# A change to a kernel

A Trainium2 kernel in raw Bass. Each change is traced through the code before it is run; then its result is given, and at the end why.

## The kernel

This version passes the check below. Parts that the changes do not touch are left out, as marked.

~~~python
from contextlib import ExitStack
import numpy as np
import concourse.bass as bass
from concourse import mybir
fp32 = mybir.dt.float32
fp32r = mybir.dt.float32r
ALU = mybir.AluOpType
ACT = mybir.ActivationFunctionType
AX = mybir.AxisListType.X
BATCH, SEQ, DIM = 64, 64, 256
ROWS = BATCH * SEQ
PART = 128
TILES = ROWS // PART
# ... lines 14 to 19 left out
        self.turn = k + c // 2
# ... lines 21 to 23 left out
def past(eng, sem, count):
    if not (isinstance(count, int) and count <= 0):
        eng.wait_ge(sem, count)
def hold(eng, sem, count, held):
    if not (isinstance(count, int) and count <= 0):
        eng.wait_ge(sem, count)
        if not isinstance(count, int):
# ... lines 31 to 37 stand in the diff
    def __init__(self):
        self.n = 0
    def one(self):
        self.n += 1
        return 1
class Router:
# ... lines 44 to 50 stand in the diff
        self.KC = DIM // PART
        self.pieces = max(GRP // 2, 1)
        self.router = sb("router", [PART, self.KC, EXPERTS])
        self.norm_w = sb("norm_w", [PART, self.KC]) if norm == "rms" else None
        self.tri, self.ones = sb("tri", [PART, PART]), sb("ones", [PART, PART])
        self.thr, self.order = sb("thr", [PART, TILES]), sb("order", [PART, 1])
# ... lines 57 to 62 stand in the diff
        self.wsum = sb("wsum", [PART, n])
        self.count, self.blocks_of = sb("count", [PART, EXPERTS]), sb("blocks_of", [PART, EXPERTS])
        self.run = [sb(f"run{i}", [PART, self.pad + EXPERTS]) for i in range(2)]
        self.base, self.ended, self.passed = sb("base", [PART, EXPERTS]), sb("ended", [PART, EXPERTS]), sb("passed", [PART, 1])
        self.kept, self.map_row = sb("kept", [PART, EXPERTS + n * EXPERTS]), sb("map_row", [1, self.blocks])
        self.slot = sb("slot", [PART, n, TOP], U32)[:] if slot is None else slot
        self.wk = sb("wk", [PART, n, TOP])[:] if wk is None else wk
        self.expert = sb("expert", [1, self.blocks], U32)[:] if expert is None else expert
# ... lines 71 to 76 stand in the diff
        self.passed_ready, self.map_ready, self.map_out = sem("passed"), sem("map"), sem("map_out")
        self.idx_ready, self.wk_ready, self.expert_ready = sem("idx"), sem("wk"), sem("expert")
        self.sent, self.saved = sem("sent"), sem("saved")
    def load(self, sp):
        c = self.c
        for dst, src in ((self.router, c[self.stage + "_router"]), (self.tri, c["moe_tri"]), (self.ones, c["moe_ones"]),
                         (self.thr, c["moe_thr"]), (self.order, c["moe_order"])):
            sp.dma_start(dst[:], src).then_inc(self.const_in, 16)
        if self.norm == "rms":
            sp.dma_start(self.norm_w[:], c[self.stage + "_norm_w"]).then_inc(self.const_in, 16)
# ... lines 87 to 92 left out
    def prepare(self, dve):
        dve.wait_ge(self.zeroed, 4)
        dve.wait_ge(self.const_in, 16 * (6 if self.norm == "rms" else 5))
        for k in range(self.KC if self.norm == "rms" else 0):
            dve.tensor_scalar(self.router[:, k, :], self.router[:, k, :], self.norm_w[:, k:k + 1], None, ALU.mult
                              ).then_inc(self.router_ready, 1)
    def spread(self, dve, g, row):
        stats, mv, var = self.stats, self.mv, self.var
        for t in range(self.GRP):
            dve.bn_stats(stats[:, t, :], row(self.GRP * g + t)).then_inc(self.stat, self.stat_ticks.one())
        dve.wait_ge(self.stat, self.stat_ticks.n)
        for t in range(self.GRP):
            dve.bn_aggr(mv[:, t, :], stats[:, t, :]).then_inc(self.stat, self.stat_ticks.one())
        dve.wait_ge(self.stat, self.stat_ticks.n)
        past(dve, self.rstd_ready, g)
        if self.norm == "layer":
            dve.tensor_scalar_add(var[:], mv[:, :, 1], EPS).then_inc(self.var_ready, 1)
        else:
            dve.tensor_tensor(var[:], mv[:, :, 0], mv[:, :, 0], ALU.mult).then_inc(self.stat, self.stat_ticks.one())
            dve.wait_ge(self.stat, self.stat_ticks.n)
            dve.tensor_tensor(var[:], var[:], mv[:, :, 1], ALU.add).then_inc(self.stat, self.stat_ticks.one())
            dve.wait_ge(self.stat, self.stat_ticks.n)
            dve.tensor_scalar_add(var[:], var[:], EPS).then_inc(self.var_ready, 1)
    def root(self, pool, g):
# ... lines 117 to 131 stand in the diff
            for k in range(self.KC):
                mm = pe.transpose(out[:, t * DIM + k * PART:t * DIM + (k + 1) * PART],
                                  self.rows[:, first + t, k * PART:(k + 1) * PART], ident)
        mm.then_inc(self.t_ready, 1)
    def keep_turned(self, act, n, src, ht):
        act.wait_ge(self.t_ready, n + 1)
        past(act, self.s_ready, n // self.pieces)
        act.activation(ht, src, ACT.Copy).then_inc(self.ht_ready, 1)
    def grade(self, pe, g, tiles, out, ht):
        if g == 0:
            pe.wait_ge(self.const_in, 16 * (6 if self.norm == "rms" else 5))
            past(pe, self.router_ready, self.KC if self.norm == "rms" else 0)
        pe.wait_ge(self.ht_ready, self.pieces * (g + 1))
        for t in range(tiles):
            for k in range(self.KC):
                mm = pe.matmul(out[:, t * self.EXPERTS:(t + 1) * self.EXPERTS], ht[:, t * DIM + k * PART:t * DIM + (k + 1) * PART],
                               self.router[:, k, :], start=(k == 0), stop=(k == self.KC - 1))
        mm.then_inc(self.s_ready, 1)
    def keep_scores(self, act, g, tiles, src):
        if g == 0:
            act.wait_ge(self.zeroed, 4)
        act.wait_ge(self.s_ready, g + 1)
        act.activation(self.score[:, g * tiles:(g + 1) * tiles, 0:self.EXPERTS],
                       src.rearrange("p (t e) -> p t e", t=tiles), ACT.Copy).then_inc(self.score_out, 1)
    def choose(self, dve, first, tiles, graded):
        s = slice(first, first + tiles)
        E, route, ticks, top8, TOP = self.EXPERTS, self.route, self.ticks, self.top8, self.TOP
        dve.wait_ge(self.score_out, graded)
        for t in range(first, first + tiles):
            dve.max(top8[:, t, :], self.score[:, t, 0:E]).then_inc(route, ticks.one())
        dve.wait_ge(route, ticks.n)
        dve.memset(top8[:, s, TOP:8], LOWEST).then_inc(route, ticks.one())
        dve.tensor_tensor(self.weight[:, s, :], self.score[:, s, 0:E], top8[:, s, 0:1].to_broadcast([PART, tiles, E]), ALU.subtract
                          ).then_inc(self.shifted, 1)
        dve.wait_ge(route, ticks.n)
        for t in range(first, first + tiles):
            dve.match_replace(self.left[:, t, :], top8[:, t, :], self.score[:, t, :], MARK).then_inc(route, ticks.one())
        dve.wait_ge(route, ticks.n)
        dve.tensor_tensor(self.picked[:, s, :], self.left[:, s, 0:E], self.score[:, s, 0:E], ALU.not_equal
                          ).then_inc(route, ticks.one())
    def tally(self, dve):
        dve.wait_ge(self.route, self.ticks.n)
        dve.tensor_reduce(self.count[:], self.picked[:].rearrange("p t e -> p e t"), AX, ALU.add).then_inc(self.count_ready, 1)
    def rank(self, pe, out):
        E, n = self.EXPERTS, self.n
        pe.wait_ge(self.count_ready, 1)
        pe.matmul(out[:, 0:E], self.ones[:], self.count[:], start=True, stop=True)
        ranks = out[:, E:E + n * E].rearrange("p (t e) -> p t e", e=E)
        mm = pe.matmul(ranks, self.tri[:], self.picked[:], start=True, stop=False)
        for t in range(n - 1):
            mm = pe.matmul(ranks[:, t + 1:, :], self.ones[:], self.picked[:, t:t + 1, :].to_broadcast([PART, n - 1 - t, E]),
                           start=False, stop=(t == n - 2))
        mm.then_inc(self.rank_ready, 1)
    def keep_ranks(self, act, src):
        act.wait_ge(self.rank_ready, 1)
        act.activation(self.kept[:], src[:, 0:self.EXPERTS * (self.n + 1)], ACT.Copy).then_inc(self.rank_out, 1)
    def place(self, dve):
        E, n, route, ticks, run, pad = self.EXPERTS, self.n, self.route, self.ticks, self.run, self.pad
# ... lines 190 to 219 left out
    def map_blocks(self, pe, out, ident):
        pe.wait_ge(self.passed_ready, 1)
        pe.matmul(out[0:1, 0:self.blocks], self.passed[:], ident[:, 0:self.blocks], start=True, stop=True).then_inc(self.map_ready, 1)
    def keep_map(self, act, src):
        act.wait_ge(self.map_ready, 1)
        act.activation(self.map_row[:], src[0:1, 0:self.blocks], ACT.Copy).then_inc(self.map_out, 1)
    def exps(self, act, stretches):
        act.wait_ge(self.shifted, stretches)
        act.activation(self.weight[:], self.weight[:], ACT.Exp).then_inc(self.exp_ready, 1)
    def weigh(self, dve):
        E, n, route, ticks, weight, wsum = self.EXPERTS, self.n, self.route, self.ticks, self.weight, self.wsum
# ... lines 231 to 251 left out
    def send(self, pool, first, last):
        to = self.c["moe_rows"][self.h]
        if first == 0:
            pool.wait_ge(self.idx_ready, 1)
        for n in range(first, min(last, self.n * self.TOP)):
            t, k = divmod(n, self.TOP)
            pool.indirect_dma_start(
                out=to, out_offset=bass.IndirectOffsetOnAxis(ap=self.slot[:, t, k:k + 1], axis=0),
                in_=self.rows[:, t, :], in_offset=None, bounds_check=self.blocks * PART - 1, oob_is_err=False
            ).then_inc(self.sent, 16)
# ... lines 262 to 266 left out
    def leave(self, sp):
        sp.wait_ge(self.idx_ready, 1)
        sp.dma_start(self.out[0], self.slot).then_inc(self.saved, 16)
        sp.wait_ge(self.wk_ready, self.TOP)
        sp.dma_start(self.out[1], self.wk).then_inc(self.saved, 16)
        sp.wait_ge(self.expert_ready, 1)
        sp.dma_start(self.out[2], self.expert).then_inc(self.saved, 16)
    def finish(self, sp):
        sp.wait_ge(self.saved, 48)
        sp.wait_ge(self.sent, 16 * self.n * self.TOP)
CLEAR = 768
CLEARS = (16, 11)
def stage_softmax_attention(nc, x_in, x_out, ctx, c):
# ... lines 280 to 286 stand in the diff
    with st:
        w_in = sb("w_in", [PART, 5, PART])
        w_out = sb("w_out", [PART, PART])
        cos_t, sin_t = sb("cos", [PART, 2 * T]), sb("sin", [PART, 2 * T])
        cols = sb("cols", [PART, 8])
        ident_f, ident = sb("ident_f", [PART, PART]), sb("ident", [PART, PART], fp32r)
        gate, shift = sb("gate", [PART, 1]), sb("shift", [PART, 1])
# ... lines 294 to 296 left out
        stats, mv = sb("stats", [PART, 6]), sb("mv", [PART, 2])
        var_eps, rstd = sb("var_eps", [PART, 1]), sb("rstd", [PART, 1])
# ... lines 299 to 309 left out
        rsum, on = sb("rsum", [PART, T]), sb("on", [PART, 2, T])
        y, xo = sb("y", [PART, 2, T]), sb("xo", [PART, KEEP, T])
        turned = sb("turned", [PART, T])
        route = Router(nc, st, "soft", "moe0", 0, c, 8, 2, "layer", 1)
        ps = lambda n, w: st.enter_context(nc.psum_tensor("soft_" + n, [PART, w], fp32))
# ... lines 315 to 319 left out
        const_in, zeroed, gate_ready, shift_ready = sem("const_in"), sem("zeroed"), sem("gate"), sem("shift")
        ident_ready, rep_init, bias_mm = sem("ident"), sem("rep_init"), sem("bias_mm")
        x_in_s, c_in_s = ([sem(f"{n}{i}") for i in range(RING // LOAD)] for n in ("x", "c"))
        stats_ready, var_ready, rstd_ready, xn_ready = sem("stats"), sem("var"), sem("rstd"), sem("xn")
# ... lines 324 to 331 left out
        y_ready, xo_ready = sem("y"), sem("xo")
# ... lines 333 to 338 left out
        routed = lambda n: 0 <= n < ROUTED
        RANK = ROUTED + 6
# ... lines 341 to 343 left out
        with nc.Block() as block:
# ... lines 345 to 349 left out
                def load(m):
                    past(sp, xo_ready, LOAD * (m - 3))
                    past(sp, v_ready, LOAD * (m - 3))
                    at = slice(LOAD * (m % 4), LOAD * (m % 4) + LOAD)
                    for buf, src, done in ((xt, x_in, x_in_s), (ct, ctx, c_in_s)):
                        sp.dma_start(buf[:, at, :], src[LOAD * m:LOAD * (m + 1)].rearrange("t p d -> p t d")
                                     ).then_inc(done[m % 4], 16)
# ... lines 357 to 393 left out
            def _(pool):
# ... lines 395 to 404 left out
                for i in every:
# ... lines 406 to 419 left out
                    if live(t):
                        pool.wait_ge(o_out, GROUPS * (t + 1))
# ... lines 422 to 428 left out
                    if live(n):
# ... lines 430 to 435 left out
                        pool.tensor_tensor(parts[:, n % 2, 0:4:2, :], roped[:].rearrange("p (n t) -> p n t", n=2),
                                           parts[:, n % 2, 1:4:2, :].bitcast(fp32), ALU.subtract).then_inc(lo_ready, 1)
                    if live(t):
# ... lines 439 to 449 stand in the diff
                act.wait_ge(zeroed, 6)
                act.activation(gate[:], cols[:, 6:7], ACT.Tanh).then_inc(gate_ready, 1)
                act.activation(rep[:].rearrange("p s g t -> p (s g) t"),
                               roped[:].unsqueeze(1).to_broadcast([PART, 4 * GROUPS, 2 * T]),
                               ACT.Identity, bias=cols[:, 5:6]).then_inc(rep_init, 1)
# ... lines 455 to 460 left out
                def keep(t, g):
                    if live(t):
                        act.wait_ge(pv_done, GROUPS * t + g + 1)
                        if g == 0:
                            past(act, pack_in[t % 2], PACK * (t // 2))
                        act.activation(o_raw[:, t % 2, g, :], p_o[g % 2][:, 0:T], ACT.Copy).then_inc(o_out, 1)
                for i in every:
# ... lines 468 to 481 left out
                    if live(n):
                        past(act, peak_in[n % 2], 64 * (n // 2))
                        act.activation(peak[0:HEADS, n % 2, :], p_x[0][0:HEADS, T:2 * T], ACT.Copy).then_inc(peak_ready, 1)
                    n = i + 3
                    if live(n):
                        past(act, pv_done, GROUPS * (n - 3))
                        act.activation(vaug[:, n % 4, :, :, 0:KC].rearrange("p c h k -> p (c h) k"),
                                       p_x[0][:, 0:T].rearrange("p (n k) -> p n k", k=KC), ACT.Copy).then_inc(vaug_ready, 1)
# ... lines 490 to 495 stand in the diff
                        route.keep_ranks(act, p_x[0])
                        route.exps(act, ROUTED // STRETCH)
                    if i == RANK + 1:
                        route.keep_map(act, p_x[0])
# ... lines 500 to 506 left out
                    if live(t):
                        act.wait_ge(wo_ready, t + 1)
                        if t == 0:
                            act.wait_ge(shift_ready, 1)
                        past(act, xo_ready, t - 1)
                        act.activation(y[:, t % 2, :], p_x[1][:, 0:T], ACT.Identity, bias=shift[:], scale=gate[:]
                                       ).then_inc(y_ready, 1)
            @block.vector
            def _(dve):
# ... lines 516 to 546 left out
                for i in every:
                    new = i + 5
                    maxima(i, 0)
                    if live(new):
# ... lines 551 to 556 left out
                        dve.tensor_scalar_add(var_eps[:], mv[:, 1:2], EPS).then_inc(var_ready, 1)
# ... lines 558 to 566 left out
                    if live(new):
                        dve.wait_ge(rstd_ready, new + 1)
                        past(dve, qkrot_ready, new - 1)
                        dve.tensor_scalar(xn[:, new % 2, :], xt[:, new % RING, :], mv[:, 0:1], rstd[:],
                                          ALU.subtract, ALU.mult).then_inc(xn_ready, 1)
# ... lines 572 to 578 stand in the diff
                    if i == RANK - 1:
                        route.tally(dve)
                    if i == RANK + 1:
                        route.place(dve)
# ... lines 583 to 590 left out
            def _(pe):
                pe.wait_ge(const_in, 16 * NCONST)
                pe.matmul(p_x[0][:, 0:8], w_out[:], cols[:], start=True, stop=True).then_inc(bias_mm, 1)
                pe.wait_ge(ident_ready, 1)
                pe.wait_ge(shift_ready, 1)
                def weigh(i, k):
                    if not live(i):
                        return
                    g, rows = pair(k)
                    if k == 0:
                        pe.wait_ge(peak_in[i % 2], 64 * (i // 2 + 1))
                    past(pe, prob_ready, PAIRS * i + k)
                    for sc in range(HALF):
                        at = T + sc * PART
                        for h, j in enumerate(rows):
                            of = slice(32 * j, 32 * j + SPLIT + 1)
                            mm = pe.matmul(p_b[:, (2 * h + sc) * T:(2 * h + sc + 1) * T],
                                           rep[of, i % 4, g, at:at + PART], rep[of, i % 4, g, 0:T], start=True, stop=True)
                    mm.then_inc(b_ready, 1)
                def score(i, at):
# ... lines 611 to 613 left out
                    g, rows = pair(k ^ 1)
# ... lines 615 to 714 left out
def _tables():
# ... lines 716 to 721 left out
    of = _rows() % 8
    return {"sa_cos": np.concatenate([cos8[of] * s, cos8[of]], 1).astype(f),
            "sa_sin": np.concatenate([sin8[of] * s, sin8[of]], 1).astype(f)}
def _layout_softmax_attention(a):
    f = np.float32
    perm = np.arange(64).reshape(8, 2, 4)[:, ::-1].reshape(64)
    rows = _rows()
# ... lines 729 to 744 left out
    cols[:, 7] = np.tile(bv, 2)[rows]
    return {"sa_w_in": w_in, "sa_w_out": w_out, "sa_cols": cols}
CHUNK = 512
CHUNKS = ROWS // CHUNK
# ... lines 749 to 755 stand in the diff
    PARTS = len(COUNT)
    FIRST = [sum(COUNT[:h]) for h in range(PARTS)]
    tiles_of = lambda h: range(FIRST[h], FIRST[h] + COUNT[h])
    NEW = COUNT[1]
    GRP = 4
    GROUPS = NEW // GRP
    BLOCKS = [moe_blocks(n, EXPERTS, TOP) for n in COUNT]
    START = [sum(BLOCKS[:h]) for h in range(PARTS)]
    ALL = sum(BLOCKS)
    part_of = lambda b: max(h for h in range(PARTS) if START[h] <= b)
    SLOTS = [n * PART for n in BLOCKS]
    W2 = 2 * HIDDEN
    RAWS = 2 if MC == 1 else 4
    st = ExitStack()
    sem = lambda n: nc.alloc_semaphore(f"{name}_{n}")
    xs_rows = c["moe_rows"]
    ys_rows = [nc.dram_tensor(f"{name}_ys_rows{h}", (SLOTS[h], DIM), fp32, kind="Internal").ap() for h in range(PARTS)]
    with st:
        def sb(n, s, d=fp32, of=st):
            return of.enter_context(nc.sbuf_tensor(f"{name}_{n}", s, d))
# ... lines 776 to 787 stand in the diff
        xd = sb("xd", [PART, SUMS, DIM])
        if 2 * TOP + SUMS < NEW:
            sb("gap", [PART, (NEW - 2 * TOP - SUMS) * DIM])
        sk = sb("sk", [PART, SUMS, DIM]) if norm == "rms" else None
        ident = sb("ident", [PART, PART])
        g_col, gate = sb("g_col", [PART, 1]), sb("gate", [PART, 1])
        wk, slot_id = sb("wk", [PART, TILES, TOP]), sb("slot_id", [PART, TILES, TOP], U32)
        expert_of = sb("expert_of", [1, ALL], U32)
        new = slice(FIRST[1], TILES)
        route = Router(nc, st, name, name, 1, c, EXPERTS, TOP, norm, GRP, slot_id[:, new, :], wk[:, new, :], expert_of[:, START[1]:], x_new)
        bank = lambda n: st.enter_context(nc.psum_tensor(f"{name}_{n}", [PART, CHUNK], fp32))
        p_t, p_gu, p_at, p_y = ([bank(f"{n}{i}") for i in range(2)] for n in ("pt", "pgu", "pat", "py"))
        const_in, gate_ready, table_in = sem("const_in"), sem("gate"), sem("table")
        x_in_s = [sem(f"x{g}") for g in range(GROUPS)]
        raw_in = [sem(f"raw{i}") for i in range(RAWS)]
        down_in, whi_ready, wlo_ready, gated = sem("down"), sem("whi"), sem("wlo"), sem("gated")
# ... lines 804 to 806 left out
        at_mm, at_ready, y_mm, y_ready = sem("at_mm"), sem("at"), sem("y_mm"), sem("y")
        ys_out = [sem(f"ys{i}") for i in range(3)]
        yg_in = [sem(f"yg{i}") for i in range(2)]
# ... lines 810 to 815 stand in the diff
        with nc.Block() as block:
            @block.sync
            def _(sp):
                def load_w(e):
                    past(sp, wlo_ready, e - RAWS + 1)
# ... lines 821 to 842 stand in the diff
                    if b == START[1]:
                        sp.wait_ge(route.sent, 16 * NEW * TOP)
                    past(sp, xt_mm, b - 2)
# ... lines 846 to 868 left out
                behind = [t for t in (combined_behind(b) for b in range(ALL)) if t is not None]
# ... lines 870 to 881 left out
            def _(pool):
# ... lines 883 to 898 left out
                pool.wait_ge(table_in, 48)
                pool.wait_ge(route.sent, 16 * NEW * TOP)
                fetch(0)
# ... lines 902 to 915 stand in the diff
                        act.activation(w_hi[:, e, :, :], raw[:, e % RAWS, :, :], ACT.Copy).then_inc(whi_ready, KC)
                    else:
# ... lines 918 to 932 stand in the diff
                        past(act, gu_mm, b + 1)
                        act.activation(xt_hi[:, b % 2, :, :], p_t[b % 2][:, 0:DIM].rearrange("p (k t) -> p k t", k=KC),
                                       ACT.Copy).then_inc(xhi_ready, 1)
# ... lines 936 to 939 left out
                                       ).then_inc(silu_ready, 1)
                    if 0 <= b < ALL:
                        act.wait_ge(at_mm, b + 1)
# ... lines 943 to 948 stand in the diff
                        h, at_ = part_of(n), (n - START[part_of(n)]) * PART
                        act.dma_start(ys_rows[h][at_:at_ + PART], ys[:, n % 3, :]
                                      ).then_inc(ys_out[n % 3], 16)
# ... lines 952 to 963 stand in the diff
                        if norm == "layer":
                            op = dve.tensor_tensor(w_lo[:, e, k, :], raw[:, e % RAWS, k, :], w_hi[:, e, k, :].bitcast(fp32), ALU.subtract)
                        else:
# ... lines 967 to 989 stand in the diff
                    row = xd[:, t % SUMS, :]
                    for k in range(TOP):
                        past(dve, added, sums.n if k else 0)
# ... lines 993 to 998 left out
                    if norm == "rms":
                        dve.wait_ge(added, sums.n)
                        dve.scalar_tensor_tensor(out=row, in0=row, scalar=gate[:], in1=sk[:, t % SUMS, :],
                                                 op0=ALU.mult, op1=ALU.add).then_inc(final, 1)
                dve.wait_ge(table_in, 48)
                dve.wait_ge(gate_ready, 1)
                for b in range(-2, ALL + 1):
                    if b + 2 < ALL:
                        dve.wait_ge(xhi_ready, b + 3)
                        past(dve, gu_mm, b + 1)
                        dve.tensor_tensor(xt_lo[:, b % 2, :, :], p_t[b % 2][:, 0:DIM].rearrange("p (k t) -> p k t", k=KC),
                                          xt_hi[:, b % 2, :, :].bitcast(fp32), ALU.subtract).then_inc(xlo_ready, 1)
                    if 0 <= b + 1 < ALL:
                        dve.wait_ge(silu_ready, b + 2)
                        past(dve, at_mm, b)
                        dve.tensor_tensor(act_f[:, (b + 1) % 2, :], silu[:, (b + 1) % 2, :],
                                          p_gu[(b + 1) % 2][:, HIDDEN:W2], ALU.mult).then_inc(act_ready, 1)
                    if b >= 1:
                        n = b - 1
# ... lines 1018 to 1023 stand in the diff
                for t in range(sum(combined_behind(b) is not None for b in range(ALL)), TILES):
                    combine(t)
# ... lines 1026 to 1043 stand in the diff
                    for k in range(KC):
                        mm = pe.transpose(p_t[b % 2][:, k * PART:(k + 1) * PART], xs[:, b % 3, k * PART:(k + 1) * PART],
                                          ident[:])
                    mm.then_inc(xt_mm, 1)
# ... lines 1048 to 1057 left out
                def turn_act(b):
                    pe.wait_ge(act_ready, b + 1)
                    past(pe, at_ready, b - 1)
                    for m in range(MC):
                        mm = pe.transpose(p_at[b % 2][:, m * PART:(m + 1) * PART],
# ... lines 1063 to 1069 stand in the diff
                                       w_d[:, bass.ds(e, 1), m, :].rearrange("p a d -> p (a d)"),
                                       start=(m == 0), stop=(m == MC - 1))
                    mm.then_inc(y_mm, 1)
                owner = {}
                for b in range(-2, ALL + 1):
                    if b + 2 < ALL:
# ... lines 1076 to 1081 stand in the diff
                    if 0 <= b < ALL:
# ... lines 1083 to 1088 stand in the diff
    col = lambda v: np.full((128, 1), v, f)
    return {"ident": np.eye(128, dtype=f),
            "moe_tri": np.triu(np.ones((128, 128), f), 1), "moe_ones": np.ones((128, 128), f),
# ... lines 1092 to 1096 left out
def stage_linear_attention(nc, x_in, x_out, ctx, c):
    KC, TPC, HEADS, HC, F = 2, CHUNK // PART, 16, 16, 64
    PAIRS, HALF = HEADS // 2, 4
    E = HC + 1
    WQ, WK, WV, WFQ, WFK, WEND = 0, 512, 1024, 1536, 2048, 2560
    st = ExitStack()
    sb = lambda n, s, d=fp32: st.enter_context(nc.sbuf_tensor(f"la_{n}", s, d))
    sem = lambda n: nc.alloc_semaphore(f"la_{n}")
    with st:
# ... lines 1106 to 1108 left out
        ident, cols, mask = sb("ident", [PART, PART]), sb("cols", [PART, 8]), sb("mask", [PART, TILES])
        bv, bo = sb("bv", [PART, DIM]), sb("bo", [PART, DIM])
        gate, half_neg = sb("gate", [PART, 1]), sb("half_neg", [PART, TPC])
        rows = sb("rows", [PART, 2, 2, TPC, DIM])
        stats, mv = sb("stats", [PART, TPC, 6]), sb("mv", [PART, TPC, 2])
        var_eps, rstd = sb("var_eps", [PART, TPC]), sb("rstd", [PART, TPC])
# ... lines 1115 to 1122 left out
        on, o_t = sb("on", [PART, 2, DIM]), sb("o_t", [PART, 2, DIM])
        xr, y, xo = sb("xr", [PART, 2, DIM]), sb("y", [PART, DIM]), sb("xo", [PART, 2, DIM])
        bank = lambda n: st.enter_context(nc.psum_tensor(f"la_{n}", [PART, CHUNK], fp32))
        p_t, p_k, p_v, p_kv, p_q, p_y = (bank(n) for n in ("ptt", "pk", "pv", "pkv", "pq", "py"))
        p_p = [bank(f"pp{i}") for i in range(2)]
        const_in, zeroed, gate_ready = sem("const_in"), sem("zeroed"), sem("gate")
        whi_ready, wlo_ready = sem("whi"), sem("wlo")
        in_s = [sem(f"in{i}") for i in range(2)]
        xr_s = [sem(f"xr{i}") for i in range(2)]
        stat, var_ready, rstd_ready, hn_ready = sem("stat"), sem("var"), sem("rstd"), sem("hn")
# ... lines 1133 to 1137 left out
        ot_mm, ot_ready, y_mm, y_ready, xo_ready = sem("ot_mm"), sem("ot"), sem("y_mm"), sem("y"), sem("xo")
# ... lines 1139 to 1167 left out
                def load(ch):
                    for k, src in enumerate((x_in, ctx)):
                        sp.dma_start(rows[:, ch.slot, k, :, :],
                                     src[bass.ds(ch.n * TPC, TPC)].rearrange("t p d -> p t d")).then_inc(in_s[ch.slot], 16)
# ... lines 1172 to 1432 left out
    wq, wk, wv, wo = (np.asarray(a[f"L1_xattn_W{n}"]) for n in "qkvo")
# ... lines 1434 to 1450 left out
QHEADS, KVHEADS, HD, RQ = 32, 8, 64, 4
def stage_causal_attention(nc, x_in, z_out, c):
    KC, PAIRS, TPC, M5 = 2, 4, CHUNK // PART, RQ + 1
    PIECE = 1024
    ZB = 3
    WQ, WK, WV, WO, WEND = 0, 4096, 5120, 6144, 10240
    PIECES = WEND // PIECE
    UNITS = CHUNKS * PAIRS
    STEPS = 2 * UNITS
    SPC = 2 * PAIRS
    st = ExitStack()
    sb = lambda n, s, d=fp32: st.enter_context(nc.sbuf_tensor(f"ca_{n}", s, d))
    sem = lambda n: nc.alloc_semaphore(f"ca_{n}")
    with st:
        w_hi, w_lo = (sb(n, [PART, WEND], fp32r) for n in ("w_hi", "w_lo"))
        ident, ident_r = sb("ident", [PART, PART]), sb("ident_r", [PART, PART], fp32r)
# ... lines 1467 to 1470 left out
        stats, mv = sb("stats", [PART, TPC, 6]), sb("mv", [PART, TPC, 2])
        var_eps, rstd = sb("var_eps", [PART, TPC]), sb("rstd", [PART, TPC])
# ... lines 1473 to 1477 left out
        RAWS = 2 * M5 * CHUNK // PIECE
# ... lines 1479 to 1484 left out
        route = Router(nc, st, "ca", "moe1", 0, c, 16, 4, "rms", TPC)
        bank = lambda n, w=1: st.enter_context(nc.psum_tensor(f"ca_{n}", [PART, w * CHUNK], fp32))
        p_s, p_p, p_t = bank("ps", 2), bank("pp"), bank("p_t")
        p_o, p_y = [bank(f"po{i}") for i in range(2)], [bank(f"py{i}") for i in range(2)]
        const_in, zeroed, const_r = sem("const_in"), sem("zeroed"), sem("const_r")
        raw_in = [sem(f"raw{i}") for i in range(RAWS)]
        whi_ready, wlo_ready = sem("whi"), sem("wlo")
        x_loaded = [sem(f"x{i}") for i in range(ZB)]
        stat, square, var_ready, rstd_ready = sem("stat"), sem("square"), sem("var"), sem("rstd")
# ... lines 1494 to 1499 left out
        s_ready, top_ready, sm_ready, prob_ready = sem("s"), sem("top"), sem("sm"), sem("prob")
        sum_ready, rsum_ready, pn_ready = sem("sum"), sem("rsum"), sem("pn")
        pt_mm, pt_ready = sem("pt_mm"), sem("pt")
        pv_ready, othi_ready, otlo_ready = sem("pv"), sem("othi"), sem("otlo")
        y_ready, zn_ready = sem("y"), sem("zn")
# ... lines 1505 to 1511 stand in the diff
        def scaled(n):
            out, at = [], n * PIECE
            while at < (n + 1) * PIECE:
# ... lines 1515 to 1534 left out
        def routing(n, place):
            ch, j = step_of(n)
            return ch - 1 if j == place and 0 <= ch - 1 < ROUTED else None
        RANK = SPC * (ROUTED + 1)
        routed_row = lambda r: lambda t: z[:, r % ZB, t - TPC * r, :]
        with nc.Block() as block:
# ... lines 1541 to 1588 left out
            def _(pool):
# ... lines 1590 to 1601 left out
                for n in steps:
# ... lines 1603 to 1613 left out
                    for place, norm in ((2, 1), (3, 2)):
                        new = fresh(n, place)
                        if new is not None:
                            root(new, norm)
                    for u, m in now[1:]:
# ... lines 1619 to 1625 stand in the diff
                for n in range(PIECES):
                    act.wait_ge(raw_in[n % RAWS], 16 * (n // RAWS + 1))
                    cuts = scaled(n)
                    for i, (lo, hi, k) in enumerate(cuts):
                        op = act.activation(w_hi[:, n * PIECE + lo:n * PIECE + hi], raw[n % RAWS][:, lo:hi], ACT.Copy,
                                            scale=1.0 if k is None else norm_w[:, k:k + 1])
                        if i == len(cuts) - 1:
                            op.then_inc(whi_ready, 1)
                def fetch(u, m):
# ... lines 1635 to 1638 left out
                    act.activation(q_f[:, p % 2, :], p_p[:], ACT.Copy).then_inc(qf_ready, 1)
# ... lines 1640 to 1998 left out
    scale = f(1 / np.sqrt(HD))
    mask = np.tile(np.where(np.tril(np.ones((64, 64), bool)), 0, -1e30).astype(f), (2, 1))
    wq, wk, wv, wo = (np.asarray(a[f"L1_ffn_w{n}"]) for n in "qkvo")
# ... lines 2002 to 2042 left out
~~~

## The check

Each version is built for the chip and then run in the instruction-level simulator with its race detector on. The run must end, and the outputs must be finite and agree with the reference within bounds. A version can fail by a data race, a semaphore race, a deadlock, NaN or inf, wrong values, a read of memory that it has not written, or a refusal by the build. The simulator fills memory that was never written with NaN and refuses most reads of bytes that still belong to an earlier tile.

## Change 1, to the kernel above

~~~diff
--- before.py
+++ after.py
@@ -31,7 +31,7 @@
             eng.sem_inc(held, 1)
 LOWEST, MARK = -3.0e38, -3.2e38
 U32 = mybir.dt.uint32
-MOE_TILES = (20, 12)
+MOE_TILES = {"moe0": (16, 16), "moe1": (20, 12)}
 def moe_blocks(tiles, experts, top):
     return (tiles * PART * top - experts) // PART + experts
 class Ticks:
@@ -44,7 +44,7 @@
     def __init__(self, nc, st, name, stage, h, c, EXPERTS, TOP, norm, GRP, slot=None, wk=None, expert=None, rows=None):
         sb = lambda n, s, d=fp32: st.enter_context(nc.sbuf_tensor(f"{name}_r_{n}", s, d))
         sem = lambda n: nc.alloc_semaphore(f"{name}_r_{n}")
-        n = MOE_TILES[h]
+        n = MOE_TILES[stage][h]
         self.n, self.h, self.c, self.stage, self.EXPERTS, self.TOP, self.norm, self.GRP = n, h, c, stage, EXPERTS, TOP, norm, GRP
         self.blocks = moe_blocks(n, EXPERTS, TOP)
         self.pad = EXPERTS // 2
@@ -57,6 +57,7 @@
         self.rows = sb("rows", [PART, n, DIM]) if rows is None else rows
         self.stats, self.mv = sb("stats", [PART, GRP, 6]), sb("mv", [PART, GRP, 2])
         self.var, self.rstd, self.half_neg = sb("var", [PART, GRP]), sb("rstd", [PART, GRP]), sb("half_neg", [PART, GRP])
+        self.shift = sb("shift", [PART, GRP])
         self.score, self.left = sb("score", [PART, n, EXPERTS + 8]), sb("left", [PART, n, EXPERTS + 8])
         self.top8 = sb("top8", [PART, n, 8])
         self.weight, self.picked, self.key = (sb(x, [PART, n, EXPERTS]) for x in ("weight", "picked", "key"))
@@ -71,6 +72,7 @@
         self.stat_ticks, self.ticks = Ticks(), Ticks()
         self.const_in, self.zeroed, self.router_ready = sem("const_in"), sem("zeroed"), sem("router_ready")
         self.stat, self.var_ready, self.rstd_ready, self.row_ready = sem("stat"), sem("var"), sem("rstd"), sem("row")
+        self.shift_ready = sem("shift")
         self.t_ready, self.ht_ready, self.s_ready, self.score_out = sem("t"), sem("ht"), sem("s"), sem("score_out")
         self.route, self.shifted, self.exp_ready = sem("route"), sem("shifted"), sem("exp")
         self.count_ready, self.rank_ready, self.rank_out = sem("count"), sem("rank"), sem("rank_out")
@@ -117,15 +119,23 @@
         pool.wait_ge(self.var_ready, g + 1)
         past(pool, self.row_ready, self.GRP * g)
         pool.tensor_tensor(self.rstd[:], self.var[:], self.half_neg[:], ALU.pow).then_inc(self.rstd_ready, 1)
-    def scale(self, eng, g, row):
-        eng.wait_ge(self.rstd_ready, g + 1)
+    def centre(self, dve, g):
+        dve.wait_ge(self.rstd_ready, g + 1)
+        past(dve, self.row_ready, self.GRP * g)
+        dve.scalar_tensor_tensor(out=self.shift[:], in0=self.mv[:, :, 0], scalar=-1.0, in1=self.rstd[:],
+                                 op0=ALU.mult, op1=ALU.mult).then_inc(self.shift_ready, 1)
+    def scale(self, act, g, row):
+        if self.norm == "layer":
+            act.wait_ge(self.shift_ready, g + 1)
+        else:
+            act.wait_ge(self.rstd_ready, g + 1)
         for i in range(self.GRP):
             t = self.GRP * g + i
             if self.norm == "layer":
-                eng.tensor_scalar(self.rows[:, t, :], row(t), self.mv[:, i, 0:1], self.rstd[:, i:i + 1],
-                                  ALU.subtract, ALU.mult).then_inc(self.row_ready, 1)
+                act.activation(self.rows[:, t, :], row(t), ACT.Identity, scale=self.rstd[:, i:i + 1], bias=self.shift[:, i:i + 1]
+                               ).then_inc(self.row_ready, 1)
             else:
-                eng.activation(self.rows[:, t, :], row(t), ACT.Copy, scale=self.rstd[:, i:i + 1]).then_inc(self.row_ready, 1)
+                act.activation(self.rows[:, t, :], row(t), ACT.Copy, scale=self.rstd[:, i:i + 1]).then_inc(self.row_ready, 1)
     def turn(self, pe, first, tiles, out, ident):
         pe.wait_ge(self.row_ready, first + tiles)
         for t in range(tiles):
@@ -280,7 +290,7 @@
     HEADS, GROUPS, KC, T, HALF, PAIRS = 16, 4, 8, 256, 2, 8
     SPLIT = 3 * KC
     LOAD, RING, KEEP = 4, 16, 4
-    ROUTED, STRETCH, SENDS = MOE_TILES[0], 4, 6
+    ROUTED, STRETCH, SENDS = MOE_TILES["moe0"][0], 4, 4
     st = ExitStack()
     sb = lambda n, s, d=fp32: st.enter_context(nc.sbuf_tensor("soft_" + n, s, d))
     sem = lambda n: nc.alloc_semaphore("soft_" + n)
@@ -439,11 +449,11 @@
                         pool.wait_ge(rsum_ready, t + 1)
                         past(pool, wo_ready, t - 1)
                         pool.tensor_tensor(on[:, t % 2, :], packed[:, t % 2, :], rsum[:], ALU.mult).then_inc(on_ready, 1)
-                    if i > RANK + 1:
+                    if RANK + 1 < i < TILES:
                         if i == RANK + 2:
                             pool.wait_ge(cleared[0], 16 * CLEARS[0])
                         route.send(pool, SENDS * (i - RANK - 2), SENDS * (i - RANK - 1))
-                route.send(pool, SENDS * (TILES + 1 - RANK), 2 * ROUTED)
+                route.send(pool, SENDS * (TILES - RANK - 2), 2 * ROUTED)
             @block.scalar
             def _(act):
                 act.wait_ge(const_in, 16 * NCONST)
@@ -490,6 +500,8 @@
                     exp(i, 6)
                     keep(i, 1)
                     exp(i, 7)
+                    if routed(i - 4):
+                        route.scale(act, i - 4, lambda t: xo[:, t % KEEP, :])
                     if routed(i - 5):
                         route.keep_turned(act, i - 5, p_x[0][:, 0:T], turned[:])
                     if i == RANK:
@@ -572,7 +584,7 @@
                     maxima(i, 5)
                     maxima(i, 6)
                     if routed(i - 4):
-                        route.scale(dve, i - 4, lambda t: xo[:, t % KEEP, :])
+                        route.centre(dve, i - 4)
                     maxima(i, 7)
                     if routed(i - 6) and (i - 5) % STRETCH == 0:
                         route.choose(dve, i - 5 - STRETCH, STRETCH, i - 5)
@@ -749,7 +761,7 @@
 def stage_experts(nc, name, x_in, x_out, w_gate, w_up, w_down, c, EXPERTS, HIDDEN, TOP, norm, skip=None):
     KC = DIM // PART
     MC = HIDDEN // PART
-    COUNT = MOE_TILES
+    COUNT = MOE_TILES[name]
     EVERY = TOP // 2
     SUMS = 6 // EVERY
     STORE_LAG, LOAD_LAG = 4, 5
@@ -776,12 +788,12 @@
         w_hi, w_lo = (sb(n, [PART, EXPERTS, KC, W2], fp32r) for n in ("w_hi", "w_lo"))
         with ExitStack() as early:
             raw = sb("raw", [PART, RAWS, KC, W2], of=early)
-            ht = sb("ht", [PART, GRP * DIM], of=early)
         w_d = sb("w_d", [PART, EXPERTS, MC, DIM])
         xs, ys = sb("xs", [PART, 3, DIM]), sb("ys", [PART, 3, DIM])
         xt_hi, xt_lo = (sb(n, [PART, 2, KC, PART], fp32r) for n in ("xt_hi", "xt_lo"))
         silu, act_f = (sb(n, [PART, 2, HIDDEN]) for n in ("silu", "act_f"))
         at = sb("at", [PART, 2, MC, PART])
+        ht = sb("ht", [PART, GRP * DIM])
         with ExitStack() as early:
             x_new = sb("x_new", [PART, NEW, DIM], of=early)
         yg = sb("yg", [PART, 2, TOP, DIM])
@@ -810,6 +822,11 @@
         xd_in = [sem(f"xd{i}") for i in range(SUMS)]
         added, final = sem("added"), sem("final")
         stored = [sem(f"stored{i}") for i in range(SUMS)]
+        UNDER = RAWS * KC * W2 // (MC * DIM)
+        behind = lambda b, first: next((g for g in range(GROUPS) if b == first + 3 * g), None)
+        MEASURE, SCALE, TURN, GRADE, CHOOSE = 0, 1, 2, 4, 5
+        RANK = CHOOSE + 3 * GROUPS
+        PLACE, MAP, WEIGH = RANK + 1, RANK + 3, RANK + 5
         def combined_behind(b):
             t, rest = divmod(b - START[1] - 6, EVERY)
             return t if rest == 0 and 0 <= t < COUNT[0] and b < ALL else None
@@ -821,22 +838,21 @@
                     for at_, w in ((0, w_gate), (HIDDEN, w_up)):
                         sp.dma_start(raw[:, e % RAWS, :, at_:at_ + HIDDEN], w[e].rearrange("(k p) h -> p k h", p=PART)
                                      ).then_inc(raw_in[e % RAWS], 16)
+                def load_down(e):
+                    sp.dma_start(w_d[:, e, :, :], w_down[e].rearrange("(k p) h -> p k h", p=PART)).then_inc(down_in, 16)
+                for e in range(RAWS):
+                    load_w(e)
+                for e in range(RAWS, EXPERTS):
+                    load_w(e)
+                for e in range(UNDER, EXPERTS):
+                    load_down(e)
                 for g in range(GROUPS):
                     at_ = FIRST[1] + GRP * g
                     sp.dma_start(x_new[:, GRP * g:GRP * (g + 1), :], x_in[at_:at_ + GRP].rearrange("t p d -> p t d")
                                  ).then_inc(x_in_s[g], 16)
-                sp.dma_start(ident[:], c["ident"]).then_inc(const_in, 16)
-                sp.dma_start(g_col[:], c[name + "_g"]).then_inc(const_in, 16)
-                route.load(sp)
-                for e in range(EXPERTS):
-                    load_w(e)
-                for dst, src in zip((slot_id[:, 0:COUNT[0], :], wk[:, 0:COUNT[0], :], expert_of[:, 0:BLOCKS[0]]), c[name + "_tables"]):
-                    sp.dma_start(dst, src).then_inc(table_in, 16)
                 sp.wait_ge(wlo_ready, EXPERTS)
-                for e in range(EXPERTS):
-                    if e == RAWS * KC * W2 // (MC * DIM):
-                        sp.wait_ge(route.s_ready, GROUPS)
-                    sp.dma_start(w_d[:, e, :, :], w_down[e].rearrange("(k p) h -> p k h", p=PART)).then_inc(down_in, 16)
+                for e in range(UNDER):
+                    load_down(e)
                 def load_rows(b):
                     h = part_of(b)
                     n = b - START[h]
@@ -902,14 +918,14 @@
                 fetch(1)
             @block.scalar
             def _(act):
+                route.load(act)
+                act.dma_start(ident[:], c["ident"]).then_inc(const_in, 16)
+                act.dma_start(g_col[:], c[name + "_g"]).then_inc(const_in, 16)
+                for dst, src in zip((slot_id[:, 0:COUNT[0], :], wk[:, 0:COUNT[0], :], expert_of[:, 0:BLOCKS[0]]), c[name + "_tables"]):
+                    act.dma_start(dst, src).then_inc(table_in, 16)
+                act.wait_ge(route.const_in, 16 * (6 if norm == "rms" else 5))
                 act.wait_ge(const_in, 32)
                 act.activation(gate[:], g_col[:], ACT.Tanh).then_inc(gate_ready, 1)
-                for g in range(GROUPS):
-                    if norm == "rms":
-                        route.scale(act, g, lambda t: x_new[:, t, :])
-                    for i in range(2):
-                        route.keep_turned(act, 2 * g + i, p_t[i][:], ht[:, 2 * i * DIM:2 * (i + 1) * DIM])
-                    route.keep_scores(act, g, GRP, p_y[g % 2][:, 0:GRP * EXPERTS])
                 def high(e):
                     act.wait_ge(raw_in[e % RAWS], 32 * (e // RAWS + 1))
                     if norm == "layer":
@@ -918,15 +934,24 @@
                         for k in range(KC):
                             act.activation(w_hi[:, e, k, :], raw[:, e % RAWS, k, :], ACT.Copy, scale=route.norm_w[:, k:k + 1]
                                            ).then_inc(whi_ready, 1)
-                high(0)
-                high(1)
-                route.keep_ranks(act, p_gu[0])
-                high(2)
-                high(3)
-                route.keep_map(act, p_at[0])
-                route.exps(act, GROUPS)
-                for e in range(4, EXPERTS):
+                for e in range(EXPERTS):
                     high(e)
+                def routing(b):
+                    g = behind(b, SCALE)
+                    if g is not None:
+                        route.scale(act, g, lambda t: x_new[:, t, :])
+                    for i in range(2):
+                        g = behind(b, TURN + i)
+                        if g is not None:
+                            route.keep_turned(act, 2 * g + i, p_y[b % 2][:], ht[:, 2 * i * DIM:2 * (i + 1) * DIM])
+                    g = behind(b, GRADE)
+                    if g is not None:
+                        route.keep_scores(act, g, GRP, p_y[b % 2][:, 0:GRP * EXPERTS])
+                    if b == RANK:
+                        route.keep_ranks(act, p_y[b % 2])
+                        route.exps(act, GROUPS)
+                    if b == MAP:
+                        route.keep_map(act, p_y[b % 2])
                 for b in range(-2, ALL + 2):
                     if b + 2 < ALL:
                         act.wait_ge(xt_mm, b + 3)
@@ -943,6 +968,7 @@
                         past(act, y_mm, b - 1)
                         act.activation(at[:, b % 2, :, :], p_at[b % 2][:, 0:HIDDEN].rearrange("p (m t) -> p m t", m=MC),
                                        ACT.Copy).then_inc(at_ready, 1)
+                    routing(b)
                     if b >= 2:
                         n = b - 2
                         act.wait_ge(y_ready, n + 1)
@@ -952,12 +978,6 @@
             @block.vector
             def _(dve):
                 sums = Ticks()
-                route.prepare(dve)
-                for g in range(GROUPS):
-                    dve.wait_ge(x_in_s[g], 16)
-                    route.spread(dve, g, lambda t: x_new[:, t, :])
-                    if norm == "layer":
-                        route.scale(dve, g, lambda t: x_new[:, t, :])
                 def low(e):
                     for k in range(KC):
                         dve.wait_ge(whi_ready, KC * e + k + 1)
@@ -967,23 +987,29 @@
                             op = dve.scalar_tensor_tensor(out=w_lo[:, e, k, :], in0=raw[:, e % RAWS, k, :], scalar=route.norm_w[:, k:k + 1],
                                                           in1=w_hi[:, e, k, :].bitcast(fp32), op0=ALU.mult, op1=ALU.subtract)
                     op.then_inc(wlo_ready, 1)
-                for g in range(GROUPS):
-                    route.choose(dve, GRP * g, GRP, g + 1)
-                route.tally(dve)
-                low(0)
-                low(1)
-                route.place(dve)
-                low(2)
-                low(3)
-                route.weigh(dve)
-                for e in range(4, EXPERTS):
+                route.prepare(dve)
+                for e in range(EXPERTS):
                     low(e)
-                if norm == "layer":
-                    dve.wait_ge(table_in, 48)
-                    dve.wait_ge(gate_ready, 1)
-                    dve.wait_ge(route.wk_ready, TOP)
-                    dve.tensor_scalar(wk[:], wk[:], gate[:], None, ALU.mult).then_inc(gated, 1)
-                    dve.wait_ge(gated, 1)
+                def routing(b):
+                    g = behind(b, MEASURE)
+                    if g is not None:
+                        dve.wait_ge(x_in_s[g], 16)
+                        route.spread(dve, g, lambda t: x_new[:, t, :])
+                        if norm == "layer":
+                            route.centre(dve, g)
+                    g = behind(b, CHOOSE)
+                    if g is not None:
+                        route.choose(dve, GRP * g, GRP, g + 1)
+                        if g == GROUPS - 1:
+                            route.tally(dve)
+                    if b == PLACE:
+                        route.place(dve)
+                    if b == WEIGH:
+                        route.weigh(dve)
+                        if norm == "layer":
+                            dve.wait_ge(route.wk_ready, TOP)
+                            dve.tensor_scalar(wk[:], wk[:], gate[:], None, ALU.mult).then_inc(gated, 1)
+                            dve.wait_ge(gated, 1)
                 def combine(t):
                     dve.wait_ge(xd_in[t % SUMS], (32 if norm == "rms" else 16) * (t // SUMS + 1))
                     dve.wait_ge(yg_in[t % 2], 16 * TOP * (t // 2 + 1))
@@ -1018,6 +1044,7 @@
                         dve.wait_ge(y_mm, n + 1)
                         past(dve, ys_out[n % 3], 16 * (n // 3))
                         dve.tensor_copy(ys[:, n % 3, :], p_y[n % 2][:, 0:DIM]).then_inc(y_ready, 1)
+                    routing(b)
                     t = combined_behind(b)
                     if t is not None:
                         combine(t)
@@ -1026,18 +1053,37 @@
             @block.tensor
             def _(pe):
                 pe.wait_ge(const_in, 32)
-                for g in range(GROUPS):
+                pe.wait_ge(wlo_ready, EXPERTS)
+                pe.wait_ge(table_in, 48)
+                def routing(b):
+                    bank = p_y[b % 2]
                     for i in range(2):
-                        past(pe, route.ht_ready, 2 * (g - 1) + i + 1)
-                        route.turn(pe, GRP * g + 2 * i, 2, p_t[i], ident[:])
-                    past(pe, route.score_out, g - 1)
-                    route.grade(pe, g, GRP, p_y[g % 2], ht)
-                route.rank(pe, p_gu[0])
-                route.map_blocks(pe, p_at[0], ident)
-                pe.wait_ge(wlo_ready, EXPERTS)
-                pe.wait_ge(down_in, 16 * EXPERTS)
-                pe.wait_ge(table_in, 48)
-                pe.wait_ge(route.expert_ready, 1)
+                        g = behind(b, TURN + i)
+                        if g is not None:
+                            past(pe, y_ready, b - 1)
+                            route.turn(pe, GRP * g + 2 * i, 2, bank, ident[:])
+                    g = behind(b, GRADE)
+                    if g is not None:
+                        past(pe, y_ready, b - 1)
+                        route.grade(pe, g, GRP, bank, ht)
+                    if b == RANK:
+                        past(pe, y_ready, b - 1)
+                        route.rank(pe, bank)
+                    if b == MAP:
+                        past(pe, y_ready, b - 1)
+                        route.map_blocks(pe, bank, ident)
+                def routed(b):
+                    for i in range(2):
+                        g = behind(b, TURN + i)
+                        if g is not None:
+                            pe.wait_ge(route.ht_ready, 2 * g + i + 1)
+                    g = behind(b, GRADE)
+                    if g is not None:
+                        pe.wait_ge(route.score_out, g + 1)
+                    if b == RANK:
+                        pe.wait_ge(route.rank_out, 1)
+                    if b == MAP:
+                        pe.wait_ge(route.map_out, 1)
                 def turn_rows(b):
                     pe.wait_ge(xs_in[b % 3], 16 * (b // 3 + 1))
                     past(pe, xlo_ready, b - 1)
@@ -1063,7 +1109,10 @@
                                           act_f[:, b % 2, m * PART:(m + 1) * PART], ident[:])
                     mm.then_inc(at_mm, 1)
                 def down(b, e):
+                    if b == 0:
+                        pe.wait_ge(down_in, 16 * EXPERTS)
                     pe.wait_ge(at_ready, b + 1)
+                    routed(b)
                     past(pe, y_ready, b - 1)
                     for m in range(MC):
                         mm = pe.matmul(p_y[b % 2][:, 0:DIM], at[:, b % 2, m, :],
@@ -1076,6 +1125,8 @@
                         turn_rows(b + 2)
                     if 0 <= b + 1 < ALL:
                         n = b + 1
+                        if n == START[1]:
+                            pe.wait_ge(route.expert_ready, 1)
                         owner[n % 3] = pe.value_load(expert_of[0:1, n:n + 1],
                                                      min_val=0, max_val=EXPERTS - 1)
                         up(n, owner[n % 3])
@@ -1083,6 +1134,7 @@
                         turn_act(b)
                     if b >= 1:
                         down(b - 1, owner[(b - 1) % 3])
+                    routing(b)
 def _layout_experts(a):
     f = np.float32
     block = lambda w: np.ascontiguousarray(np.asarray(w).reshape(2, 128, -1).transpose(1, 0, 2))
@@ -1505,7 +1557,7 @@
         stored = [sem(f"stored{i}") for i in range(2)]
         NCONST = 7
         route.tables(nc)
-        ROUTED = MOE_TILES[0] // TPC
+        ROUTED = MOE_TILES["moe1"][0] // TPC
         SENDS = 5
         def step_of(n):
             return n // SPC, n % SPC
@@ -1619,7 +1671,7 @@
                         add(u, m)
                     if n > RANK + 1:
                         route.send(pool, SENDS * (n - RANK - 2), SENDS * (n - RANK - 1))
-                route.send(pool, SENDS * (STEPS + 2 - RANK - 2), 4 * MOE_TILES[0])
+                route.send(pool, SENDS * (STEPS + 2 - RANK - 2), 4 * MOE_TILES["moe1"][0])
             @block.scalar
             def _(act):
                 act.wait_ge(const_in, 16 * NCONST)
~~~

### Trace

1. Hunks, in order.
- `MOE_TILES` becomes a dict: moe0 (16, 16), moe1 (20, 12). Router indexes it by stage.
- Router gains `shift` [128, GRP] and semaphore `shift_ready`.
- `centre` (DVE) is added; `scale` is now always on ScalarE.
- Softmax: ROUTED 16, SENDS 4, new send bounds, `scale` on ACT, `centre` on DVE.
- Experts: COUNT by name; `ht` leaves the first early stack; UNDER, `behind` and the step constants are new.
- SP: weights first, down weights split at UNDER, then `x_new`. Constants and tables move to ACT.
- ACT, DVE and PE route inside the block loop through `p_y[b % 2]`. The waits on `down_in` and `expert_ready` move.
- Causal: two lookups by "moe1".

2. Sizes. The Routers pass "moe0" or "moe1" as stage, and the experts stage passes `name` as stage, so the keys match. Blocks for moe0: (16·256-8)//128+8 = 39 each, START[1]=39, ALL=78. For moe1: 95 and 63, START[1]=95, ALL=158. In the experts stages the rank output is E(n+1) = 8·17 = 136 columns, or 16·13 = 208, both under 512. CLEARS·768 is 12288 and 8448 rows; moe1 needs 12160 and 8064, moe0 4992. Any other use of `MOE_TILES` would be in lines left out.

3. Softmax counts. RANK=22. `choose` runs at i=9, 13, 17, 21, and at 21 `routed(15)` holds. `tally` is at 21, ranks at 22, `place` at 23. Sends for i=24..31 cover [0,4) to [28,32), which is 32 = 2·16. The tail is `send(pool, 32, 32)`, empty. `finish` wants 16·16·2 = 512, which matches. The issue of the clears awaited at i=24 is left out.

4. Is `shift` or `rstd` overwritten while ACT reads it? `centre(g)` waits `past(dve, self.row_ready, self.GRP * g)`, so every earlier `scale` has finished. `root` waits the same count before rewriting `rstd`. `centre(g)` itself is ordered before `root(g+1)` through `shift_ready`, then ACT, then `row_ready`. `mv` is rewritten by `bn_aggr` only after `spread` has waited on `self.stat` for the `bn_stats` issued behind `centre`, so `centre` has finished. `scalar=-1.0` is an immediate with SBUF tensors, and scale and bias are [128,1] SBUF operands; the Trainium skill's ScalarE page allows both as pointer operands. x·rstd - mean·rstd is the same value up to rounding.

5. Softmax reads `xo[:, t % KEEP, :]` on ACT now. Can tile t+4 overwrite it early? The xo writer is left out, but it takes `y`, which ACT produces at the end of an iteration, after that iteration's `scale(i-4)`. For y of a tile no newer than i, tile t+4's y follows scale(t) on ACT, so a writer that waits `y_ready` is ordered. Could DVE wait at iteration i, ahead of `centre`, for a y from the end of ACT iteration i? That would be a cycle, as ACT now waits for `centre` first. The deciding lines are left out; this remains a risk, not a finding.

6. Expert memory. UNDER = RAWS·KC·W2/(MC·DIM). With MC=2: 4·2·512/512 = 8; with MC=1: 2·2·256/256 = 4. One expert of `w_d` is MC·1024 bytes, so UNDER experts are 16384 or 4096 bytes, exactly the size of `raw`. Downs from UNDER upward lie past `raw` and may load at once; the rest follow `sp.wait_ge(wlo_ready, EXPERTS)`, and `low` waits `whi_ready`, so both readers are finished. `ht` (4096 bytes) is now live alone, so the removed `s_ready` wait has nothing left to protect. HIDDEN per stage is not printed, so no total can be formed.

7. `x_new` overlay. moe0: yg 4, xd 6, gap 6 = 16 rows. moe1: 8+3+1 = 12. Both equal NEW. Pool's `fetch(0)` waits `route.sent` in full. SP waits the same at START[1], and combining begins at START[1]+6. The `xd` load lines are left out.

8. Startup. ACT issues the constants and tables, then waits both constant semaphores; `high` needs `norm_w`, covered by `route.const_in`. DVE `prepare` waits the same before `low`. SP's `load_w(e)` needs only `wlo_ready`, fed by DVE and ACT, neither of which waits for a later SP load there. `down` for b=0 waits all of `down_in`. No cycle forms.

9. Steps. Group g: measure 3g, scale 3g+1, turns 3g+2 and 3g+3, grade 3g+4, choose 3g+5. Turns and grade fall in different residues mod 3, so one bank is used once per step. moe0: RANK 17, PLACE 18, MAP 20, WEIGH 22. moe1: 14, 15, 17, 19. All lie before START[1]. `behind` is reassigned only as a local list in SP's function.

10. Is `p_y[b % 2]` free in PE `routing(b)`? Its last matmul was block b-2, in `down(b-2)` at iteration b-1. `past(pe, y_ready, b - 1)` says blocks 0..b-2 were copied. At b=2 that is `y_ready`≥1: block 0 left bank 0. At b=17, `y_ready`≥16: block 15 left bank 1. DVE meanwhile copies block b-1 from the other bank. The next write is `down(b)` in iteration b+1, behind `routed(b)`: `ht_ready` 2g+i+1, `score_out` g+1, `rank_out` or `map_out`. For the final turn of moe0 (g=3, i=1, b=12) that is 8, just what `keep_turned` number 7 gives. No bank collision.

11. Does the loop deadlock? PE `down(b-1)` needs `at_ready` b and ACT `routing(b-1)`. That ACT part needs PE `routing(b-1)`, already issued, and, where b-1 is a scale step 3g+1, also the `shift_ready` or `rstd_ready` that `scale` waits for. PE `routing(b)` needs y copy b-2 from DVE iteration b-1, which needs `down(b-2)` from PE iteration b-1. `keep_turned` needs `s_ready` g, given by the grade at 3g+1, before 3g+2. DVE `centre(g)` at 3g needs Pool's root and so `row_ready` 4g, from ACT step 3g-2. Choose at 3g+5 follows scores at 3g+4. Rank needs the tally of RANK-3. `place` follows `rank_out` of the step before. Map at RANK+3 follows `passed_ready`. These close, provided that `map_out` is awaited in `weigh` and not in `place`; both bodies are left out.

12. First reads. ACT `scale` reads `x_new` through DVE's `x_in_s[g]` wait and the var/rstd chain. PE's grade waits `const_in` and `router_ready`, which also covers `tri` and `ones` for rank. `value_load` for n<START[1] reads what `table_in` delivered; at n=START[1] it waits `expert_ready`. In the layer case, `wk` gating follows `table_in`, `gate_ready` and `wk_ready`; moe0 combines first at b=45, after b=22. `exps` waits `shifted` = GROUPS, all given by RANK-3.

13. Weighing. No printed line gives a fault. The riskiest new access is routing's PE write into `p_y[b % 2]`, closed by `past(pe, y_ready, b - 1)` before it and by `routed(b)` before the next `down`. Remaining doubt rests on the place of the softmax xo wait, the unseen waits of `place`, and unprinted sizes. The forecast is that the version passes.

Verdict before the run: it passes the check (chance of passing: 77 in 100).

### Result

The version passed the check. It also gave the right result on a Trainium2 chip.

## Why change 1 passed

A near version failed with a data race:

~~~text
RaceCondition: Single-core race (core 0)
READ(moe1_r_norm_w) without proper synchronization with prior op WRITE(moe1_r_norm_w) that updates moe1_r_const_in to 96, but this READ only waited on moe1_r_const_in >= 0 since its last clear or decrement (368 increments before that are not counted). The prior op is SDMA packets on HWDGE queue of SP (qSPDynamicHW) engines 0,1,2,3,4,5,6,7,8,9,10,11,12,13,14,15 (#1605 on engine 0).
[cut]
~~~

From that version to this one:

~~~diff
--- before.py
+++ after.py
@@ -843,9 +843,4 @@
                 for e in range(RAWS):
                     load_w(e)
-                sp.dma_start(ident[:], c["ident"]).then_inc(const_in, 16)
-                sp.dma_start(g_col[:], c[name + "_g"]).then_inc(const_in, 16)
-                route.load(sp)
-                for dst, src in zip((slot_id[:, 0:COUNT[0], :], wk[:, 0:COUNT[0], :], expert_of[:, 0:BLOCKS[0]]), c[name + "_tables"]):
-                    sp.dma_start(dst, src).then_inc(table_in, 16)
                 for e in range(RAWS, EXPERTS):
                     load_w(e)
@@ -924,4 +919,10 @@
             @block.scalar
             def _(act):
+                route.load(act)
+                act.dma_start(ident[:], c["ident"]).then_inc(const_in, 16)
+                act.dma_start(g_col[:], c[name + "_g"]).then_inc(const_in, 16)
+                for dst, src in zip((slot_id[:, 0:COUNT[0], :], wk[:, 0:COUNT[0], :], expert_of[:, 0:BLOCKS[0]]), c[name + "_tables"]):
+                    act.dma_start(dst, src).then_inc(table_in, 16)
+                act.wait_ge(route.const_in, 16 * (6 if norm == "rms" else 5))
                 act.wait_ge(const_in, 32)
                 act.activation(gate[:], g_col[:], ACT.Tanh).then_inc(gate_ready, 1)
@@ -987,7 +988,7 @@
                                                           in1=w_hi[:, e, k, :].bitcast(fp32), op0=ALU.mult, op1=ALU.subtract)
                     op.then_inc(wlo_ready, 1)
+                route.prepare(dve)
                 for e in range(EXPERTS):
                     low(e)
-                route.prepare(dve)
                 def routing(b):
                     g = behind(b, MEASURE)
~~~

The easiest place to break is the first read of `norm_w` in the experts stage. The weight split now runs before any routing. In rms form, `high` scales with `route.norm_w[:, k:k + 1]` on ScalarE, and `low` uses `scalar=route.norm_w[:, k:k + 1]` on VectorE. `norm_w` arrives by DMA as the sixth transfer on `route.const_in`, which makes 96.

In the near version ScalarE waited only for `const_in` 32 before `high(0)`. VectorE ran `low` before `route.prepare(dve)`. Neither engine waited for `route.const_in` before these reads, so both were open. The message shows this: a READ of `moe1_r_norm_w` that waited for `moe1_r_const_in >= 0` against a DMA write reaching 96. It does not name the reading engine; ScalarE's `high` is the likely one.

This version adds `act.wait_ge(route.const_in, 16 * (6 if norm == "rms" else 5))` before `high` and puts `route.prepare(dve)`, with the same wait, before `low`. The issue of the loads also moves from SP to ScalarE, but that issue order with no wait at all would prove nothing. The Trainium skill's DMA page says the data has landed only at the full semaphore count. The rule comes from that page and from the message.

For the bank reuse, `past(pe, y_ready, b - 1)` and `routed(b)` hold.

The trace in hindsight. Step 8 decided it: it finds that `norm_w` is covered by `route.const_in` on ScalarE and by `prepare` ahead of `low` on VectorE, which is exactly what the near version lacked. Step 13 ranked the `p_y[b % 2]` write as riskier; step 10 closes that soundly. Steps 5, 7 and 11 rested partly on left-out lines: the `xo` writer, the `xd` loads, and where `map_out` is awaited. Step 6 could form no space total. The pass settles those doubts for this version: no cycle, no race and no space refusal.

To carry over. When weight preparation is moved ahead of a routine that held the constant wait, check on each engine that reads the constant for a full-count wait on its DMA semaphore before the first read.
